# A change to a kernel

A Trainium2 kernel in raw Bass. Each change is traced through the code before it is run; then its result is given, and at the end why.

## The inputs

The reference program's inputs, by name, type and shape:

~~~text
x: float32 [2, 512, 128]
cond_1024: float32 [2, 128]
L0_cond_wi: float32 [128, 128]
L0_cond_ni: float32 [128]
L0_cond_wf: float32 [128, 128]
L0_cond_nf: float32 [128]
L0_cond_wg: float32 [128, 128]
L0_cond_ng: float32 [128]
L0_cond_wo: float32 [128, 128]
L0_cond_no_: float32 [128]
L0_cond_gn: float32 [128]
L0_cond_wm1: float32 [1024, 128]
L0_cond_nm1: float32 [128]
L0_cond_wm2: float32 [128, 512]
L0_cond_nm2: float32 [512]
L0_cond_wa0: float32 [128, 128]
L0_cond_na0: float32 [128]
L0_cond_wa1: float32 [1152, 128]
L0_cond_na1: float32 [128]
L0_cond_wa2: float32 [128, 576]
L0_cond_na2: float32 [576]
L0_cond_wa3: float32 [768, 128]
L0_cond_ba3: float32 [768]
L0_cond_na3: float32 [128]
L0_cond_wr: float32 [768]
L0_cond_wa4: float32 [768, 768]
L0_cond_ba4: float32 [768]
L0_cond_na4: float32 [768]
L1_cond_Wqkv: float32 [128, 384]
L1_cond_Wproj: float32 [128, 128]
L1_cond_bproj: float32 [128]
L1_cond_W1: float32 [128, 512]
L1_cond_b1: float32 [512]
L1_cond_W2: float32 [512, 128]
L1_cond_b2: float32 [128]
L1_cond_g1: float32 [128]
L1_cond_be1: float32 [128]
L1_cond_g2: float32 [128]
L1_cond_be2: float32 [128]
L1_cond_Wada: float32 [128, 768]
L1_cond_bada: float32 [768]
~~~

## The kernel

This version passes the check below. Parts that the changes do not touch are left out, as marked.

~~~python
from contextlib import ExitStack
import numpy as np
import concourse.bass as bass
import concourse.mybir as mybir
FP32 = mybir.dt.float32
BF16 = mybir.dt.bfloat16
ALU = mybir.AluOpType
ACT = mybir.ActivationFunctionType
AX = mybir.AxisListType
P = 128
B = 2
L = 512
D = 128
NT = L // P
H = 16
HD = D // H
MLP = 4 * D
ADA = 576
ADAC = -(-ADA // P)
OUT6 = 6 * D
OC = OUT6 // P
MAGIC = 12582912.0
CLIP = 1e-5
BF16_ONES = 1.0 + 2.0 ** -9 - 2.0 ** -16
BIG = -1e30
def _spans(*items):
    at, out = 0, {}
    for name, width in items:
        out[name] = (at, at + width)
        at += width
    return out, at
CW, CW_N = _spans(("wa0", D), ("wa1", 2 * ADA), ("wa2", ADAC * D), ("wa3", OUT6))
MW, MW_N = _spans(("wi", D), ("wf", D), ("wg", D), ("wo", D), ("wm1", 2 * MLP), ("wm2", MLP))
LW, LW_N = _spans(("Wada", OUT6), ("Wqkv", 3 * D), ("Wproj", D), ("W1", MLP), ("W2", MLP))
CR, CR_N = _spans(("c", D), ("na0", D), ("na1", D), ("na2", ADAC * P), ("na3", D), ("ba3", OUT6),
                  ("wr", OUT6), ("na4", OUT6), ("sel", 2 * P))
BR, BR_N = _spans(("ni", D), ("nf", D), ("ng", D), ("gn", D), ("no", D), ("nm1", D), ("nm2", MLP),
                  ("ba4", OUT6), ("bproj", D), ("b2", D))
CC, CC_N = _spans(("cT", B), ("g", 2), ("be", 2), ("b1", 4), ("bada", 4))
R1, R1_N = _spans(("bgate", 2 * D))
KC, KC_N = _spans(("ident", P), ("maskQ", P), ("maskK", P), ("count", 16))
W4_ROUND = (0, 1, 2, 5)
W4_STEPS = (3, 4)
MAIN = ["wi", "wf", "wg", "wo", "wm1", "wm2"]
WCOL = {n: i for i, n in enumerate(["wa0", "wa1", "wa2", "wa3", "wi", "wf", "wg", "wo", "wm1", "wm2", "wa4"])}
WCOUNT = {"wa0": D * D, "wa1": 2 * ADA * D, "wa2": D * ADA, "wa3": OUT6 * D, "wi": D * D, "wf": D * D,
          "wg": D * D, "wo": D * D, "wm1": 2 * MLP * D, "wm2": D * MLP, "wa4": OUT6 * OUT6}
Q_PART = [0, 0, 1, 1, 0, 2]
K_PART = [0, 1, 0, 1, 2, 0]
SROWS = HD * len(Q_PART)
XROWS = SROWS + 3
ROWS = P // B
HG = 4
NG = H // HG
QK_SCALE = (HD ** -0.5, 1.0)
S_ITEMS = [(0, 0, 4), (1, 0, 2), (1, 2, 2)] + [(2, j, 1) for j in range(HG)] + [(3, j, 1) for j in range(HG)]
N_GROUPS = B * NG
def _rotation():
    order = []
    for n in range(N_GROUPS + 1):
        for i in range(len(S_ITEMS)):
            if n < N_GROUPS:
                order.append((n, i))
            if i == 2 and n >= 1:
                order.append((n - 1, "maxima"))
    return {what: k for k, what in enumerate(order)}
NUMBER = _rotation()
S_BANKS = (4, 5, 7)
ATT_BANKS = (7, 2)
PROJ_BANKS = (4, 3)
XHAT_BANKS = (5, 6)
W1_BANKS = ((7, 4, 5, 0), (2, 3, 0, 2))
W2_BANKS = (1, 4)
E_OLD = {1: 3, 4: 4}
E_NEW = {7: 0, 9: 1, 10: 2}
PV_AT = {5: 0, 6: 1, 7: 3, 10: 2}
SEMAPHORES = [
    "atT_pe", "atT_ready", "at_pe", "attn_ready", "biased", "c_gate", "c_mean", "c_mm", "c_q", "c_root", "c_row",
    "c_scale", "c_ssq", "c_tr", "c_xq", "consts_set", "dq4_pe", "dve_seq", "fT_pe", "fT_ready", "g_ready",
    "gate_pe", "gated", "gelu_ready", "h_ready", "half_ready", "hrow_pe", "inv_ready", "ld_bcast", "ld_col",
# ... lines 81 to 89 left out
def build(nc, x, cond_w, wa4, cond_rows, main_w, l1_w, bcast_rows, cols, rows1, consts, out):
    with ExitStack() as ctx:
        def allocator(stack):
            return lambda name, shape, dt=FP32: stack.enter_context(nc.sbuf_tensor(name, shape, dt))
        ps = ctx.enter_context(nc.psum_tensor("ps", [P, 8 * 512], FP32))
        def bank(i, n=1):
            return ps[:, i * 512:(i + n) * 512]
        sb = allocator(ctx)
        k_f = sb("k_f", [P, KC_N])
        k_b = sb("k_b", [P, KC_N], BF16)
# ... lines 100 to 117 left out
        w2_g = sb("w2_g", [P, B, MLP])
        b2_g = sb("b2_g", [P, B, D])
        xmT = [sb(f"xmT{b}", [P, L]) for b in range(B)]
        QS = [sb(f"QS{b}", [P, H, L], BF16) for b in range(B)]
        negmax = [sb(f"negmax{i}", [P, NT, HG]) for i in range(2)]
        nmrest = sb("nmrest", [P, NT, HG])
        nmpart = [sb(f"nmpart{i}", [P, NT, 3, HG], BF16) for i in range(2)]
        nmT = [sb(f"nmT{i}", [3 * HG, L], BF16) for i in range(2)]
        pvs = [sb(f"pvs{i}", [P, L]) for i in range(2)]
        rden = [sb(f"rden{i}", [P, NT * HG, 1]) for i in range(2)]
# ... lines 128 to 180 left out
        PT = [sb("PT0", [P, 5, 1024])]
        splitting = ExitStack()
        st = allocator(splitting)
        part = [[[st(f"part{b}{i}{p}", [P, L], BF16) for p in range(3)] for i in range(2)] for b in range(B)]
        rest = [[st(f"rest{b}{i}", [P, L]) for i in range(2)] for b in range(B)]
        splitting.close()
        PT.append(sb("PT1", [P, 5, 1024]))
        KS1, KS0 = (sb(f"KS{b}", [P, H, L], BF16) for b in (1, 0))
        KS = [KS0, KS1]
        V1 = [sb(f"V1{b}", [P, NT, H, HD + 1]) for b in range(B)]
        hid = [PT[b][:, 0:2, :].rearrange("p a n -> p (a n)") for b in range(B)]
        S = {n: ctx.enter_context(nc.semaphore(n)) for n in SEMAPHORES}
        ld_cw = [ctx.enter_context(nc.semaphore(f"ld_cw{i}")) for i in range(4)]
        q_stacked, k_stacked, k_stacked_gp, nm_stacked = ([ctx.enter_context(nc.semaphore(f"{n}_stacked{i}")) for i in range(2)]
                                            for n in ("q", "k", "k_gp", "nm"))
        ld_w4 = [ctx.enter_context(nc.semaphore(f"ld_w4{i}")) for i in range(2)]
        ident = k_f[:, slice(*KC["ident"])]
        ident_b = k_b[:, slice(*KC["ident"])]
        maskq_b = k_b[:, slice(*KC["maskQ"])]
        maskk_b = k_b[:, slice(*KC["maskK"])]
        def tok(t, n=D):
            return slice(t * n, (t + 1) * n)
        def tiles(b):
            return slice(b * NT, (b + 1) * NT)
        def over_tiles(v):
            return v.unsqueeze(1).to_broadcast([P, NT, v.shape[-1]])
        def brow_of(name):
            return brow[:, slice(*BR[name])]
        def crow_of(name, n=None):
            a, z = CR[name]
            return crow[:, a:z if n is None else a + n]
        def par_of(b, i):
            return over_tiles(par[:, b, i * D:(i + 1) * D])
        def cs_of(k, i, j=1):
            return cs[:, k, i:i + j]
        def mean_of(name, p=P):
            return wmean[0:p, WCOL[name]:WCOL[name] + 1]
        def weights(name, c=None):
            a, z = (CW if name in CW else MW)[name]
            n = {"wa2": D, "wm2": D}.get(name, z - a)
            return (cwq if name in CW else mwq)[:, a + (c or 0) * n:a + (c or 0) * n + n]
        COND = [(D, 1, "na0", "wa0", D, 0), (D, 1, "na1", "wa1", 2 * ADA, 1), (ADA, ADAC, "na2", "wa2", D, 0),
                (D, 1, "na3", "wa3", OUT6, 1), (OUT6, OC, "na4", "wa4", OUT6, 0)]
        RMS = 5
        block = ctx.enter_context(nc.Block())
        K_GP = 16 * K_PART.count(0)
        K_SP = 16 * len(K_PART) - K_GP
        def stack_parts(queue, b, i, wanted=range(3)):
            k_done = k_stacked_gp[b] if wanted == (0,) else k_stacked[b]
            stack, parts, done = ((QS[b], Q_PART, q_stacked[b]), (KS[b], K_PART, k_done))[i]
            for want in wanted:
                queue.wait_ge((S["part0"], S["part1"], S["part2"])[want], 2 * b + i + 1)
                for slot in [s for s, p in enumerate(parts) if p == want]:
                    first = b * ROWS + slot * HD
                    queue.dma_start(stack[first:first + HD, :, :], part[b][i][want][:, :]).then_inc(done, 16)
        @block.sync
        def _(sp):
            sp.dma_start(crow[:, :], cond_rows).then_inc(S["ld_rows"], 16)
            for i, name in enumerate(("wa0", "wa1", "wa2", "wa3")):
                sp.dma_start(cw[:, slice(*CW[name])], cond_w[:, slice(*CW[name])]).then_inc(ld_cw[i], 16)
                if i == 0:
                    sp.dma_start(k_f[:, :], consts).then_inc(S["ld_const"], 16)
                    sp.dma_start(ccol[:, :], cols).then_inc(S["ld_col"], 16)
            sp.dma_start(xs[:, :, :], x.rearrange("p (t d) -> p t d", d=D)).then_inc(S["ld_x"], 16)
            half = OC // 2
            for i in range(2):
                sp.dma_start(w4[:, half * i:half * (i + 1), :],
                             wa4[:, half * i * OUT6:half * (i + 1) * OUT6].rearrange("p (c n) -> p c n", n=OUT6)
                             ).then_inc(ld_w4[i], 16)
            sp.dma_start(mw[:, :], main_w).then_inc(S["ld_mainw"], 16)
            sp.dma_start(brow[:, :], bcast_rows.to_broadcast([P, BR_N])).then_inc(S["ld_bcast"], 16)
            sp.dma_start(row1[:, :], rows1).then_inc(S["ld_l1"], 16)
            sp.dma_start(lw[:, :], l1_w).then_inc(S["ld_l1"], 16)
            for b in range(B):
                sp.wait_ge(S["stack_init"], B)
                stack_parts(sp, b, 0)
                sp.wait_ge(S["stack_init"], B + b + 1)
                stack_parts(sp, b, 1, (1, 2))
            for n in range(B * NG):
                b, g = divmod(n, NG)
                sp.wait_ge(S["s_used"], NUMBER[n, "maxima"] + 1)
                sp.dma_start(QS[b][b * ROWS + SROWS:b * ROWS + XROWS, g * HG:(g + 1) * HG, :],
                             nmT[n % 2][:, :]
                             ).then_inc(nm_stacked[n % 2], 16)
            for b in range(B):
                sp.wait_ge(S["y_ready"], b + 1)
                sp.dma_start(out[:, b * NT * D:(b + 1) * NT * D].rearrange("p (t d) -> p t d", d=D),
                             xs[:, tiles(b), :]).then_inc(S["stored"], 16)
            sp.wait_ge(S["stored"], 16 * B)
        @block.gpsimd
        def _(pool):
            nc.gpsimd.memset(ones[:, :], 1.0).then_inc(S["consts_set"], 1)
            nc.gpsimd.memset(mhalf[:, :], -0.5).then_inc(S["consts_set"], 1)
            nc.gpsimd.memset(cu[:, :], 0.0).then_inc(S["consts_set"], 1)
            pool.wait_ge(S["consts_set"], 3)
            def root(r, v):
                return nc.gpsimd.tensor_tensor(r, v, mhalf[0:v.shape[0], 0:v.shape[-1]], ALU.pow)
            def low(dst, src, name):
                c = WCOL[name]
                nc.gpsimd.tensor_scalar(dst, src, whalf[:, 1, c:c + 1], None, ALU.is_lt).then_inc(S["low_ready"], 1)
            def c_root(n, k):
                pool.wait_ge(S["c_mean"], n + 1)
                root(cs_of(k, 2), cs_of(k, 1)).then_inc(S["c_root"], 1)
            c_root(0, 0)
# ... lines 285 to 303 left out
            for stage in range(3):
# ... lines 305 to 311 left out
                if stage == 0:
# ... lines 313 to 322 left out
                                                ).then_inc(S["gated"], 1)
                        nc.gpsimd.tensor_tensor(b2_g[:, b, :], brow_of("b2"), gm, ALU.mult
                                                ).then_inc(S["gated"], 1)
                    for b in range(B):
                        nc.gpsimd.memset(QS[b][:, :, :].bitcast(FP32), 0.0).then_inc(S["stack_init"], 1)
            pool.wait_ge(S["m_q"], 3 * B)
            nc.gpsimd.memset(KS[0][:, :, :].bitcast(FP32), BF16_ONES).then_inc(S["stack_init"], 1)
            for b in range(B):
                pool.wait_ge(S["ln_var"], B + b + 1)
                root(rstd[:, tiles(b)], veps[:, tiles(b)]).then_inc(S["ln_root"], 1)
            for stage in range(3, 5):
                for b in range(B if stage == 3 else 0):
                    pool.wait_ge(S["mx_ready"], B + b + 1)
                    nc.gpsimd.tensor_tensor(u3[b][:, 0, :, :], mx[b][:, :, :], over_tiles(brow_of("nm1")), ALU.mult
                                            ).then_inc(S["ug_ready"], 1)
                if stage == 4:
                    for t in range(NT):
                        for b in range(B):
                            pool.wait_ge(S["prod_ready"], B * t + b + 1)
                            nc.gpsimd.tensor_tensor(uh[b][:, t, :], prod[b][t % 2][:, :], brow_of("nm2"), ALU.mult
                                                    ).then_inc(S["uh_raw"], 1)
                for b in range(B):
                    pool.wait_ge(S["m_mean"], B * stage + b + 1)
                    root(rms[b][:, stage, :], vms[b][:, stage, :]).then_inc(S["m_root"], 1)
            nc.gpsimd.memset(KS[1][:, :, :].bitcast(FP32), BF16_ONES).then_inc(S["stack_init"], 1)
            for b in range(B):
                pool.wait_ge(S["ln_var"], 2 * B + b + 1)
                root(rstd[:, tiles(b)], veps[:, tiles(b)]).then_inc(S["ln_root"], 1)
            pool.wait_ge(S["x2_ready"], B)
            pool.wait_ge(S["ln_root"], 3 * B)
            for b in range(B):
                nc.gpsimd.memset(V1[b][:, :, :, HD:HD + 1], 1.0).then_inc(S["v_ones"], 1)
                pool.wait_ge(S["stack_init"], B + b + 1)
                stack_parts(pool, b, 1, (0,))
            pool.wait_ge(S["gated"], 4 * B)
            pool.wait_ge(S["xhat_ready"], B)
            for b in range(B):
                nc.gpsimd.tensor_tensor(xs[:, tiles(b), :], xs[:, tiles(b), :], over_tiles(bproj_g[:, b, :]), ALU.add
                                        ).then_inc(S["biased"], 1)
            for b in range(B):
                pool.wait_ge(S["ln_var"], 3 * B + b + 1)
                root(rstd[:, tiles(b)], veps[:, tiles(b)]).then_inc(S["ln_root"], 1)
                pool.wait_ge(S["xhat_ready"], B + b + 1)
# ... lines 366 to 368 left out
        def _(act):
            def magnitudes(src, name, c=0):
                nc.scalar.activation(junk[:, 0:src.shape[-1]], src, ACT.Abs,
                                     accum_out=wsum[:, WCOL[name] + c:WCOL[name] + c + 1]
                                     ).then_inc(S["wsum_ready"], 1)
            def load_table(fn, i):
                nc.scalar.activation(unused[:, i:i + 1], ones[:, 0:1], fn)
# ... lines 376 to 415 left out
            def round4(c):
                nc.scalar.activation(w4[:, c, :], w4[:, c, :], ACT.Copy, bias=MAGIC, scale=winv[:, 10:11]
                                     ).then_inc(S["w4_magic"], 1)
                act.wait_ge(S["w4_magic"], W4_ROUND.index(c) + 1)
                nc.scalar.activation(w4q[:, c, :], w4[:, c, :], ACT.Copy, bias=-MAGIC).then_inc(S["w4_rounded"], 1)
# ... lines 421 to 467 left out
            def to_columns(dst, src, n):
                act.wait_ge(S["m_tr"], n + 1)
                nc.scalar.activation(dst, src, ACT.Copy, bias=-MAGIC).then_inc(S["m_xq"], 1)
# ... lines 471 to 473 left out
            def gate(b, j):
                act.wait_ge(S["m_mm"], 3 * b + j + 1)
                act.wait_ge(S["m_dq"], b + 1)
                for t in range(NT):
                    ins = nc.scalar.activation(fg[b][:, j, t, :], bank(4 * b + (3, 0, 1)[j])[:, tok(t)], ACT.Sigmoid,
                                               scale=dq[b][:, j, t:t + 1])
                ins.then_inc(S["sig_ready"], 1)
# ... lines 481 to 499 left out
            def quantise(b, stage, dst):
                act.wait_ge(S["minv_ready"], B * (stage - 1) + b + 1)
                for t in range(NT // 2, NT):
                    nc.scalar.activation(dst[:, t, :], dst[:, t, :], ACT.Copy, bias=MAGIC,
                                         scale=minv[b][:, 0, t:t + 1]
                                         ).then_inc(S["uh_ready_act" if stage == 4 else "m_q_act"], 1)
# ... lines 506 to 535 left out
            def modulate_columns(b, i):
                act.wait_ge(S["xhatT_pe"], B * i + b + 1)
                src = bank((4 * b + 1, XHAT_BANKS[b])[i])
                nc.scalar.activation(xmT[b][:, :], src, ACT.Identity, bias=scol[:, i, b:b + 1],
                                     scale=gcol[:, i, b:b + 1]).then_inc(S["xmT_ready"], 1)
            def columns_of_attention(b):
                act.wait_ge(S["atT_pe"], b + 1)
                nc.scalar.activation(xmT[b][:, :], bank(ATT_BANKS[b]), ACT.Copy).then_inc(S["atT_ready"], 1)
# ... lines 544 to 560 left out
            def exp_slot(n, s):
                if s == 0 and n >= 2:
                    act.wait_ge(S["pv_pe"], n - 1)
                if s == 0 and n == 1:
                    for b in range(B):
                        act.wait_ge(q_stacked[b], 16 * len(Q_PART))
                        act.wait_ge(k_stacked[b], K_SP)
                        act.wait_ge(k_stacked_gp[b], K_GP)
                use = 5 * n + s
                act.wait_ge(S["st_pe"], use + 1)
                nc.scalar.activation(PT[n % 2][:, s, :], bank(2 * (use % 2), 2), ACT.Exp
                                     ).then_inc(S["p_ready"], 1)
            for n in range(N_GROUPS + 3):
                if n >= 3:
# ... lines 575 to 587 left out
            def gelu(b):
                for c in range(MLP // P):
                    act.wait_ge(S["w1_pe"], 4 * b + c + 1)
                    nc.scalar.activation(hid[b][:, c * L:(c + 1) * L], bank(W1_BANKS[b][c]), ACT.Gelu,
                                         bias=ccol[:, CC["b1"][0] + c:CC["b1"][0] + c + 1]
                                         ).then_inc(S["gelu_ready"], 1)
# ... lines 594 to 597 left out
        def _(dve):
            seq = [0]
            def then(ins):
                seq[0] += 1
                ins.then_inc(S["dve_seq"], 1)
                dve.wait_ge(S["dve_seq"], seq[0])
            def later(ins):
                seq[0] += 1
                ins.then_inc(S["dve_seq"], 1)
            def settle():
                dve.wait_ge(S["dve_seq"], seq[0])
            V = nc.vector
# ... lines 610 to 622 left out
            def high(dst, src, name, lows):
                c = WCOL[name]
                if lows:
                    dve.wait_ge(S["low_ready"], lows)
                then(V.scalar_tensor_tensor(dst, src, whalf[:, 0, c:c + 1], dst, ALU.is_gt, ALU.subtract))
            def ternary(dst, src, name):
                c = WCOL[name]
                then(V.tensor_scalar(dst, src, whalf[:, 1, c:c + 1], None, ALU.is_lt))
                high(dst, src, name, 0)
            def clip4(c):
                dve.wait_ge(S["w4_rounded"], W4_ROUND.index(c) + 1)
                then(V.tensor_scalar(w4q[:, c, :], w4q[:, c, :], -1.0, 1.0, ALU.max, ALU.min))
            def high4(c):
                high(w4q[:, c, :], w4[:, c, :], "wa4", 2 + W4_STEPS.index(c) + 1)
# ... lines 637 to 647 left out
            def ln_apply(ts, n, done=None):
                dve.wait_ge(S["ln_root"], n)
                for t in ts:
                    ins = V.tensor_scalar(xhat[:, t, :], xs[:, t, :], bnmv[:, t, 0:1], rstd[:, t:t + 1],
                                          ALU.subtract, ALU.mult)
                    if done is not None and t == ts[-1]:
                        ins.then_inc(done, 1)
                    elif t == ts[-1]:
                        then(ins)
            def c_mean(k, n, i, eps):
                dve.wait_ge(S["c_ssq"], i)
                V.tensor_scalar(cs_of(k, 1), cs_of(k, 0), 1.0 / n, eps, ALU.mult, ALU.add).then_inc(S["c_mean"], 1)
# ... lines 660 to 668 left out
            def row_done(ins, i):
                ins.then_inc(S["c_row"], 1)
                dve.wait_ge(S["c_row"], i)
            def c_scale(k):
                n, chunks, _, w, _, _ = COND[k]
                V.scalar_tensor_tensor(cs_of(k, 7), cs_of(k, 5), mean_of(w, B), cs_of(k, 2), ALU.mult, ALU.mult
                                       ).then_inc(S["c_scale"], 1)
            def c_columns(k):
                chunks = COND[k][1]
                dve.wait_ge(S["c_tr"], k + 1)
                V.tensor_scalar(cxq[:, 0:chunks, :].rearrange("p c b -> p (c b)"), bank(6)[:, 0:chunks * B],
                                MAGIC, None, ALU.subtract).then_inc(S["c_xq"], 1)
# ... lines 681 to 754 left out
            def parameters(b):
                dve.wait_ge(S["c_mm"], 5 + b)
                V.scalar_tensor_tensor(par[:, b, :], bank(2 * b, 2)[:, 0:OUT6], dq4[:, b:b + 1], brow_of("ba4"),
                                       ALU.mult, ALU.add).then_inc(S["par_ready"], 1)
                dve.wait_ge(S["par_ready"], b + 1)
            def modulate(b, i):
                then(V.scalar_tensor_tensor(mx[b][:, :, :], par_of(b, i + 1), 1.0, xhat[:, tiles(b), :],
                                            ALU.add, ALU.mult))
                V.tensor_tensor(mx[b][:, :, :], mx[b][:, :, :], par_of(b, i), ALU.add).then_inc(S["mx_ready"], 1)
            def m_mean(b, stage, width=D, eps=1e-8):
                dve.wait_ge(S["m_ssq"], (B * stage + b + 1) * NT if width == D else B * NT * (stage + 1) - (B - 1 - b))
                V.tensor_scalar(vms[b][:, stage, :], ssq[b][:, stage, :], 1.0 / width, eps, ALU.mult, ALU.add
                                ).then_inc(S["m_mean"], 1)
# ... lines 768 to 779 left out
            def m_scales(b, stage, names):
                for j, name in enumerate(names):
                    ins = V.scalar_tensor_tensor(dq[b][:, j, :], stepq[b][:, j, :], mean_of(name), rms[b][:, stage, :],
                                                 ALU.mult, ALU.mult)
                ins.then_inc(S["m_dq"], 1)
                return ins
            def m_quantise(b, j, ts=range(NT)):
                for t in ts:
                    ins = V.tensor_scalar(u3[b][:, j, t, :], u3[b][:, j, t, :], minv[b][:, j, t:t + 1], MAGIC,
                                          ALU.mult, ALU.add)
                ins.then_inc(S["m_q"], 1)
# ... lines 791 to 795 left out
            def main_clip(first, end):
                cols = slice(MW[MAIN[first]][0], MW[MAIN[end - 1]][1])
                dve.wait_ge(S["main_rounded"], end)
                V.tensor_scalar(mwq[:, cols], mwq[:, cols], -1.0, 1.0, ALU.max, ALU.min).then_inc(S["main_ready"], 1)
# ... lines 800 to 822 left out
            def silu(b, j):
                for t in range(NT):
                    ins = V.scalar_tensor_tensor(fg[b][:, j, t, :], bank(4 * b + (3, 0, 1)[j])[:, tok(t)],
                                                 dq[b][:, j, t:t + 1], fg[b][:, j, t, :], ALU.mult, ALU.mult)
                then(ins)
# ... lines 828 to 870 left out
            def seq_wait(ins, done, value):
                ins.then_inc(done, 1)
                dve.wait_ge(done, value)
# ... lines 874 to 914 left out
            def gated_copies(b):
                dve.wait_ge(S["uhT_pe"], b + 1)
                for c in range(MLP // P // 2, MLP // P):
                    V.tensor_scalar(xh[b][:, c, :], bank(4 * b + c), -MAGIC, None, ALU.add
                                    ).then_inc(S["xh_ready_dve"], 1)
# ... lines 920 to 938 left out
            def row_maxima(n, i):
                qt, h0, nh = S_ITEMS[i]
                k = NUMBER[n, i]
                w = (qt + 1) * P
                dve.wait_ge(S["s_pe"], k + 1)
                V.tensor_reduce(negmax[n % 2][:, qt, h0:h0 + nh],
                                bank(S_BANKS[k % 3])[:, 0:nh * w].rearrange("p (h w) -> p h w", w=w),
                                AX.X, ALU.max, negate=True).then_inc(S["s_used"], 1)
            def split_maxima(n):
                nm, pt = negmax[n % 2], nmpart[n % 2]
                dve.wait_ge(S["s_used"], NUMBER[n, len(S_ITEMS) - 1] + 1)
                then(V.tensor_copy(pt[:, :, 0, :], nm[:, :, :]))
                then(V.tensor_tensor(nmrest[:, :, :], nm[:, :, :], pt[:, :, 0, :], ALU.subtract))
                then(V.tensor_copy(pt[:, :, 1, :], nmrest[:, :, :]))
                V.tensor_tensor(pt[:, :, 2, :], nmrest[:, :, :], pt[:, :, 1, :], ALU.subtract
                                ).then_inc(S["nm_ready"], 1)
            def copy_maxima(n):
                k = NUMBER[n, "maxima"]
                dve.wait_ge(S["s_pe"], k + 1)
                if n >= 2:
                    dve.wait_ge(nm_stacked[n % 2], 16 * (n // 2))
                V.tensor_copy(nmT[n % 2][:, :], bank(S_BANKS[k % 3])[0:3 * HG, 0:L // 2].bitcast(BF16)
                              ).then_inc(S["s_used"], 1)
            def divide(n):
                b, g = divmod(n, NG)
                dve.wait_ge(S["at_pe"], n + 1)
                src = bank(6).rearrange("p (n w) -> p n w", w=32)
                then(V.reciprocal(rden[n % 2][:, :, :], src[:, :, HD:HD + 1]))
                V.tensor_tensor(attn[b][:, :, g * HG * HD:(g + 1) * HG * HD].rearrange("p t (h d) -> p t h d", d=HD),
                                src[:, :, 0:HD].rearrange("p (t h) d -> p t h d", h=HG),
                                rden[n % 2][:, :, :].rearrange("p (t h) d -> p t h d", h=HG)
                                .to_broadcast([P, NT, HG, HD]), ALU.mult).then_inc(S["attn_ready"], 1)
            def add_attention(b):
                dve.wait_ge(S["pr_pe"], b + 1)
                dve.wait_ge(S["biased"], b + 1)
                then(V.tensor_tensor(xs[:, tiles(b), :], xs[:, tiles(b), :],
                                     bank(PROJ_BANKS[b]).rearrange("p (t d) -> p t d", d=D), ALU.add))
                ln_stats(list(range(b * NT, b * NT + NT)), 1e-5)
# ... lines 977 to 1000 left out
        def _(pe):
            T = nc.tensor
            def totals(first, n, sums):
                pe.wait_ge(S["wsum_ready"], sums)
                bk = 4 if first == 4 else 7
                T.matmul(bank(bk)[:, first:first + n], ones[:, :], wsum[:, first:first + n], start=True, stop=True
                         ).then_inc(S["wtot_pe"], 1)
            def c_transpose(k):
                pe.wait_ge(S["c_q"], k + 1)
                for c in range(COND[k][1]):
                    ins = T.transpose(bank(6)[:, c * B:(c + 1) * B], cq[:, tok(c)], ident[0:B, 0:B])
                ins.then_inc(S["c_tr"], 1)
# ... lines 1013 to 1070 left out
            def to_columns(dst, src, done):
                for t in range(NT):
                    ins = T.transpose(dst[:, tok(t)], src(t), ident)
                ins.then_inc(done, 1)
            def rows_product(b, dst, j, name, done):
                for t in range(NT):
                    ins = T.matmul(dst[:, tok(t)], xq3[b][:, j, tok(t)], weights(name), start=True, stop=True)
                ins.then_inc(done, 1)
# ... lines 1079 to 1131 left out
            def second_product(b):
                pe.wait_ge(S["xh_ready"], 2 * (b + 1))
                pe.wait_ge(S["xh_ready_dve"], 2 * (b + 1))
                for t in range(NT):
                    for c in range(MLP // P):
                        ins = T.matmul(bank(4 * b)[:, tok(t)], xh[b][:, c, tok(t)], weights("wm2", c),
                                       start=(c == 0), stop=(c == MLP // P - 1))
                ins.then_inc(S["wm2_pe"], 1)
# ... lines 1140 to 1156 left out
            def score_item(n, i):
# ... lines 1158 to 1161 left out
                if k >= 3:
                    pe.wait_ge(S["s_used"], k - 2)
                if i == 0:
                    pe.wait_ge(q_stacked[b], 16 * len(Q_PART))
                    pe.wait_ge(k_stacked[b], K_SP)
                    pe.wait_ge(k_stacked_gp[b], K_GP)
                    pe.wait_ge(S["part2"], 2 * B)
                    pe.wait_ge(S["v_ready"], B)
                    pe.wait_ge(S["v_ones"], b + 1)
                for j in range(nh):
                    h = g * HG + h0 + j
                    dst = bank(S_BANKS[k % 3])[:, j * w:(j + 1) * w]
                    T.matmul(dst, QS[b][:, h, tok(qt)], KS[b][:, h, 0:w], start=True, stop=False)
                    ins = T.matmul(dst[:, w - P:w], ident_b, maskq_b, start=False, stop=True)
                ins.then_inc(S["s_pe"], 1)
            def maxima(n):
                k = NUMBER[n, "maxima"]
                pe.wait_ge(S["s_used"], k - 2)
                pe.wait_ge(S["nm_ready"], n + 1)
                dst = bank(S_BANKS[k % 3])[0:3 * HG, 0:L // 2].bitcast(BF16)
                for t in range(NT):
                    ins = T.transpose(dst[:, tok(t)], nmpart[n % 2][:, t, :, :].rearrange("p a h -> p (a h)"), ident_b)
                ins.then_inc(S["s_pe"], 1)
            def exp_slot(n, s):
                b, g = divmod(n, NG)
                use = 5 * n + s
                if s == 0:
                    pe.wait_ge(nm_stacked[n % 2], 16 * (n // 2 + 1))
                if use >= 2:
                    pe.wait_ge(S["p_ready"], use - 1)
                ks = [(s, 0, 0), (s, 1, L), (s, 3, L + 3 * P)] if s < 4 else [(j, 2, 2 * P * j) for j in range(HG)]
                for j, kt, at in ks:
                    h = g * HG + j
                    dst = bank(2 * (use % 2), 2)[:, at:at + L - kt * P]
                    T.matmul(dst, KS[b][:, h, tok(kt)], QS[b][:, h, kt * P:L], start=True, stop=False)
                    ins = T.matmul(dst[:, 0:P], ident_b, maskk_b, start=False, stop=True)
                ins.then_inc(S["st_pe"], 1)
            def values(n, kt):
                b, g = divmod(n, NG)
                pe.wait_ge(S["p_ready"], 5 * n + (5 if kt == 2 else 4))
                if kt == 0:
                    if n:
                        pe.wait_ge(S["attn_ready"], n)
                for j in range(HG):
                    at = (0, L, 4096 + 2 * P * j, L + 3 * P)[kt] + (0 if kt == 2 else 1024 * j)
                    src = PT[n % 2][:, :, :].rearrange("p s n -> p (s n)")[:, at:at + L - kt * P]
                    ins = T.matmul(bank(6)[32 * j:32 * j + HD + 1, kt * P:L], V1[b][:, kt, g * HG + j, :], src,
                                   start=(kt == 0), stop=(kt == 2))
                if kt == 2:
                    ins.then_inc(S["pv_pe"], 1)
            def values_rows(n):
                pe.wait_ge(S["pv_ready"], n + 1)
                to_columns(bank(6), lambda t: pvs[n % 2][:, tok(t)], S["at_pe"])
            def columns_of_attention(b):
                pe.wait_ge(S["attn_ready"], NG * (b + 1))
                to_columns(bank(ATT_BANKS[b]), lambda t: attn[b][:, t, :], S["atT_pe"])
            def projection(b):
                pe.wait_ge(S["gated"], 4 * B)
                pe.wait_ge(S["atT_ready"], b + 1)
                for t in range(NT):
                    ins = T.matmul(bank(PROJ_BANKS[b])[:, tok(t)], xmT[b][:, tok(t)], wproj_g[:, b, :],
                                   start=True, stop=True)
                ins.then_inc(S["pr_pe"], 1)
            def norm_columns(b):
                pe.wait_ge(S["xhat_ready"], B + b + 1)
                to_columns(bank(XHAT_BANKS[b]), lambda t: xhat[:, b * NT + t, :], S["xhatT_pe"])
            def up(b, cs):
                pe.wait_ge(S["xmT_ready"], B + b + 1)
                a = LW["W1"][0]
                for c in cs:
                    T.matmul(bank(W1_BANKS[b][c]), lw[:, a + c * P:a + (c + 1) * P], xmT[b][:, :],
                             start=True, stop=True).then_inc(S["w1_pe"], 1)
            def down(b, t, c, dst):
                pe.wait_ge(S["gelu_ready"], 4 * b + c + 1)
                return T.matmul(dst, hid[b][:, c * L + t * P:c * L + (t + 1) * P], w2_g[:, b, c * D:(c + 1) * D],
                                start=(c == 0), stop=(c == MLP // P - 1))
# ... lines 1238 to 1275 left out
def kernel(**inputs):
# ... lines 1277 to 1281 left out
    f32 = _np.float32
    def chunks(w):
        return w.reshape(-1, P, w.shape[1]).transpose(1, 0, 2).reshape(P, -1)
    def pad(v, n):
        return _np.concatenate([v, _np.zeros((n - v.shape[0],) + v.shape[1:], v.dtype)])
    def rows2(v):
        return _np.broadcast_to(v, (B, v.shape[-1]))
    qkv = a["L1_Wqkv"].reshape(D, 3, H, HD)
    qkv = _np.concatenate([qkv[:, :2].transpose(0, 1, 3, 2).reshape(D, 2 * D), qkv[:, 2].reshape(D, D)], 1)
    sel = _np.zeros((B, B * P), f32)
    for b in range(B):
        sel[b, b * P:(b + 1) * P] = 1.0
    i = _np.arange(P)
    counts = _np.array([1.0 / WCOUNT[name] for name in WCOL] + [0.0] * (16 - len(WCOL)), f32)
    packed = {
        "x": a["x"].reshape(B * NT, P, D).transpose(1, 0, 2).reshape(P, -1),
        "cond_w": _np.concatenate([a["wa0"].T, a["wa1"].T, chunks(pad(a["wa2"].T, ADAC * P)), a["wa3"].T], 1),
        "wa4": chunks(a["wa4"].T),
        "cond_rows": _np.concatenate([a["cond_1024"], rows2(a["na0"]), rows2(a["na1"]), rows2(pad(a["na2"], ADAC * P)),
                                      rows2(a["na3"]), rows2(a["ba3"]), rows2(a["wr"]), rows2(a["na4"]), sel], 1),
        "main_w": _np.concatenate([a["wi"].T, a["wf"].T, a["wg"].T, a["wo"].T, a["wm1"].T, chunks(a["wm2"].T)], 1),
        "l1_w": _np.concatenate([a["L1_Wada"], qkv, a["L1_Wproj"], a["L1_W1"], chunks(a["L1_W2"])], 1),
        "bcast_rows": _np.concatenate([a["ni"], a["nf"], a["ng"], a["gn"], a["no_"], a["nm1"], a["nm2"], a["ba4"],
                                       a["L1_bproj"], a["L1_b2"]])[None],
        "cols": _np.concatenate([a["cond_1024"].T, _np.stack([a["L1_g1"], a["L1_g2"], a["L1_be1"], a["L1_be2"]], 1),
                                 a["L1_b1"].reshape(-1, P).T, a["L1_bada"].reshape(OC, P).T[:, [0, 1, 3, 4]]], 1),
        "rows1": _np.concatenate([a["L1_bada"][2 * D:3 * D], a["L1_bada"][5 * D:]])[None],
        "consts": _np.concatenate([_np.eye(P, dtype=f32), _np.where(i[None] > i[:, None], f32(BIG), f32(0)),
                                   _np.where(i[:, None] > i[None], f32(BIG), f32(0)),
                                   _np.broadcast_to(counts, (P, 16))], 1),
    }
    nc = _bacc.Bacc("TRN2", target_bir_lowering=False, num_devices=1)
    arrays, args = {}, []
    for name, v in packed.items():
        v = _np.ascontiguousarray(v)
        arrays[f"in_{name}"] = v
        args.append(nc.dram_tensor(f"in_{name}", v.shape, _mybir.dt.from_np(v.dtype), kind="ExternalInput").ap())
    args.append(nc.dram_tensor("out_rows", (P, B * NT * D), FP32, kind="ExternalOutput").ap())
# ... lines 1320 to 1324 left out
~~~

## The check

Each version is built for the chip and then run in the instruction-level simulator with its race detector on. The run must end, and the outputs must be finite and agree with the reference within bounds. A version can fail by a data race, a semaphore race, a deadlock, NaN or inf, wrong values, a read of memory that it has not written, or a refusal by the build. The simulator fills memory that was never written with NaN and refuses most reads of bytes that still belong to an earlier tile.

## Change 1, to the kernel above

~~~diff
--- before.py
+++ after.py
@@ -38,7 +38,8 @@
                   ("ba4", OUT6), ("bproj", D), ("b2", D))
 CC, CC_N = _spans(("cT", B), ("g", 2), ("be", 2), ("b1", 4), ("bada", 4))
 R1, R1_N = _spans(("bgate", 2 * D))
-KC, KC_N = _spans(("ident", P), ("maskQ", P), ("maskK", P), ("count", 16))
+KC, KC_N = _spans(("ident", P), ("pickLo", P), ("pickHi", P), ("maskQlo", P), ("maskQhi", P // 2),
+                  ("maskKlo", P // 2), ("maskKhi", P), ("count", 16))
 W4_ROUND = (0, 1, 2, 5)
 W4_STEPS = (3, 4)
 MAIN = ["wi", "wf", "wg", "wo", "wm1", "wm2"]
@@ -49,11 +50,12 @@
 K_PART = [0, 1, 0, 1, 2, 0]
 SROWS = HD * len(Q_PART)
 XROWS = SROWS + 3
-ROWS = P // B
+ROWS = P // 2
 HG = 4
 NG = H // HG
+HH = H // 2
 QK_SCALE = (HD ** -0.5, 1.0)
-S_ITEMS = [(0, 0, 4), (1, 0, 2), (1, 2, 2)] + [(2, j, 1) for j in range(HG)] + [(3, j, 1) for j in range(HG)]
+S_ITEMS = [(0, 0, 2), (0, 2, 2), (1, 0, 2), (1, 2, 2)] + [(qt, j, 1) for qt in (2, 3) for j in (0, 2, 1, 3)]
 N_GROUPS = B * NG
 def _rotation():
     order = []
@@ -72,8 +74,9 @@
 W1_BANKS = ((7, 4, 5, 0), (2, 3, 0, 2))
 W2_BANKS = (1, 4)
 E_OLD = {1: 3, 4: 4}
-E_NEW = {7: 0, 9: 1, 10: 2}
+E_NEW = {7: 0, 9: 1, 11: 2}
 PV_AT = {5: 0, 6: 1, 7: 3, 10: 2}
+PV_SLOTS = {0: 2, 1: 4, 3: 4, 2: 5}
 SEMAPHORES = [
     "atT_pe", "atT_ready", "at_pe", "attn_ready", "biased", "c_gate", "c_mean", "c_mm", "c_q", "c_root", "c_row",
     "c_scale", "c_ssq", "c_tr", "c_xq", "consts_set", "dq4_pe", "dve_seq", "fT_pe", "fT_ready", "g_ready",
@@ -118,10 +121,11 @@
         w2_g = sb("w2_g", [P, B, MLP])
         b2_g = sb("b2_g", [P, B, D])
         xmT = [sb(f"xmT{b}", [P, L]) for b in range(B)]
-        QS = [sb(f"QS{b}", [P, H, L], BF16) for b in range(B)]
+        QS = [sb(f"QS{b}", [P, HH, L], BF16) for b in range(B)]
+        KS = [sb(f"KS{b}", [P, HH, L], BF16) for b in range(B)]
         negmax = [sb(f"negmax{i}", [P, NT, HG]) for i in range(2)]
         nmrest = sb("nmrest", [P, NT, HG])
-        nmpart = [sb(f"nmpart{i}", [P, NT, 3, HG], BF16) for i in range(2)]
+        nmpart = [sb(f"nmpart{i}", [P, NT, 2, 3, HG // 2], BF16) for i in range(2)]
         nmT = [sb(f"nmT{i}", [3 * HG, L], BF16) for i in range(2)]
         pvs = [sb(f"pvs{i}", [P, L]) for i in range(2)]
         rden = [sb(f"rden{i}", [P, NT * HG, 1]) for i in range(2)]
@@ -185,8 +189,6 @@
         rest = [[st(f"rest{b}{i}", [P, L]) for i in range(2)] for b in range(B)]
         splitting.close()
         PT.append(sb("PT1", [P, 5, 1024]))
-        KS1, KS0 = (sb(f"KS{b}", [P, H, L], BF16) for b in (1, 0))
-        KS = [KS0, KS1]
         V1 = [sb(f"V1{b}", [P, NT, H, HD + 1]) for b in range(B)]
         hid = [PT[b][:, 0:2, :].rearrange("p a n -> p (a n)") for b in range(B)]
         S = {n: ctx.enter_context(nc.semaphore(n)) for n in SEMAPHORES}
@@ -196,8 +198,13 @@
         ld_w4 = [ctx.enter_context(nc.semaphore(f"ld_w4{i}")) for i in range(2)]
         ident = k_f[:, slice(*KC["ident"])]
         ident_b = k_b[:, slice(*KC["ident"])]
-        maskq_b = k_b[:, slice(*KC["maskQ"])]
-        maskk_b = k_b[:, slice(*KC["maskK"])]
+        def k_of(name, rows):
+            return k_b[rows, slice(*KC[name])]
+        def half_rows(j, n=ROWS):
+            first = j // 2 * ROWS
+            return slice(first, first + n)
+        def slot_head(g, j):
+            return g * 2 + j % 2
         def tok(t, n=D):
             return slice(t * n, (t + 1) * n)
         def tiles(b):
@@ -223,16 +230,18 @@
                 (D, 1, "na3", "wa3", OUT6, 1), (OUT6, OC, "na4", "wa4", OUT6, 0)]
         RMS = 5
         block = ctx.enter_context(nc.Block())
-        K_GP = 16 * K_PART.count(0)
-        K_SP = 16 * len(K_PART) - K_GP
+        K_GP = 16 * 2 * K_PART.count(0)
+        K_SP = 16 * 2 * len(K_PART) - K_GP
         def stack_parts(queue, b, i, wanted=range(3)):
             k_done = k_stacked_gp[b] if wanted == (0,) else k_stacked[b]
             stack, parts, done = ((QS[b], Q_PART, q_stacked[b]), (KS[b], K_PART, k_done))[i]
             for want in wanted:
                 queue.wait_ge((S["part0"], S["part1"], S["part2"])[want], 2 * b + i + 1)
                 for slot in [s for s, p in enumerate(parts) if p == want]:
-                    first = b * ROWS + slot * HD
-                    queue.dma_start(stack[first:first + HD, :, :], part[b][i][want][:, :]).then_inc(done, 16)
+                    for half in range(2):
+                        first = half * ROWS + slot * HD
+                        queue.dma_start(stack[first:first + HD, :, :], part[b][i][want][half * ROWS:(half + 1) * ROWS, :]
+                                        ).then_inc(done, 16)
         @block.sync
         def _(sp):
             sp.dma_start(crow[:, :], cond_rows).then_inc(S["ld_rows"], 16)
@@ -251,17 +260,17 @@
             sp.dma_start(brow[:, :], bcast_rows.to_broadcast([P, BR_N])).then_inc(S["ld_bcast"], 16)
             sp.dma_start(row1[:, :], rows1).then_inc(S["ld_l1"], 16)
             sp.dma_start(lw[:, :], l1_w).then_inc(S["ld_l1"], 16)
-            for b in range(B):
-                sp.wait_ge(S["stack_init"], B)
+            sp.wait_ge(S["stack_init"], B)
+            for b in range(B):
                 stack_parts(sp, b, 0)
-                sp.wait_ge(S["stack_init"], B + b + 1)
                 stack_parts(sp, b, 1, (1, 2))
             for n in range(B * NG):
                 b, g = divmod(n, NG)
                 sp.wait_ge(S["s_used"], NUMBER[n, "maxima"] + 1)
-                sp.dma_start(QS[b][b * ROWS + SROWS:b * ROWS + XROWS, g * HG:(g + 1) * HG, :],
-                             nmT[n % 2][:, :]
-                             ).then_inc(nm_stacked[n % 2], 16)
+                for half in range(2):
+                    sp.dma_start(QS[b][half * ROWS + SROWS:half * ROWS + XROWS, 2 * g:2 * g + 2, :],
+                                 nmT[n % 2][half * 3 * HG // 2:(half + 1) * 3 * HG // 2, :]
+                                 ).then_inc(nm_stacked[n % 2], 16)
             for b in range(B):
                 sp.wait_ge(S["y_ready"], b + 1)
                 sp.dma_start(out[:, b * NT * D:(b + 1) * NT * D].rearrange("p (t d) -> p t d", d=D),
@@ -272,6 +281,8 @@
             nc.gpsimd.memset(ones[:, :], 1.0).then_inc(S["consts_set"], 1)
             nc.gpsimd.memset(mhalf[:, :], -0.5).then_inc(S["consts_set"], 1)
             nc.gpsimd.memset(cu[:, :], 0.0).then_inc(S["consts_set"], 1)
+            for b in range(B):
+                nc.gpsimd.memset(KS[b][:, :, :].bitcast(FP32), BF16_ONES).then_inc(S["stack_init"], 1)
             pool.wait_ge(S["consts_set"], 3)
             def root(r, v):
                 return nc.gpsimd.tensor_tensor(r, v, mhalf[0:v.shape[0], 0:v.shape[-1]], ALU.pow)
@@ -323,10 +334,6 @@
                                                 ).then_inc(S["gated"], 1)
                         nc.gpsimd.tensor_tensor(b2_g[:, b, :], brow_of("b2"), gm, ALU.mult
                                                 ).then_inc(S["gated"], 1)
-                    for b in range(B):
-                        nc.gpsimd.memset(QS[b][:, :, :].bitcast(FP32), 0.0).then_inc(S["stack_init"], 1)
-            pool.wait_ge(S["m_q"], 3 * B)
-            nc.gpsimd.memset(KS[0][:, :, :].bitcast(FP32), BF16_ONES).then_inc(S["stack_init"], 1)
             for b in range(B):
                 pool.wait_ge(S["ln_var"], B + b + 1)
                 root(rstd[:, tiles(b)], veps[:, tiles(b)]).then_inc(S["ln_root"], 1)
@@ -344,7 +351,6 @@
                 for b in range(B):
                     pool.wait_ge(S["m_mean"], B * stage + b + 1)
                     root(rms[b][:, stage, :], vms[b][:, stage, :]).then_inc(S["m_root"], 1)
-            nc.gpsimd.memset(KS[1][:, :, :].bitcast(FP32), BF16_ONES).then_inc(S["stack_init"], 1)
             for b in range(B):
                 pool.wait_ge(S["ln_var"], 2 * B + b + 1)
                 root(rstd[:, tiles(b)], veps[:, tiles(b)]).then_inc(S["ln_root"], 1)
@@ -352,7 +358,7 @@
             pool.wait_ge(S["ln_root"], 3 * B)
             for b in range(B):
                 nc.gpsimd.memset(V1[b][:, :, :, HD:HD + 1], 1.0).then_inc(S["v_ones"], 1)
-                pool.wait_ge(S["stack_init"], B + b + 1)
+                pool.wait_ge(S["stack_init"], B)
                 stack_parts(pool, b, 1, (0,))
             pool.wait_ge(S["gated"], 4 * B)
             pool.wait_ge(S["xhat_ready"], B)
@@ -945,18 +951,20 @@
                                 bank(S_BANKS[k % 3])[:, 0:nh * w].rearrange("p (h w) -> p h w", w=w),
                                 AX.X, ALU.max, negate=True).then_inc(S["s_used"], 1)
             def split_maxima(n):
-                nm, pt = negmax[n % 2], nmpart[n % 2]
+                nm = negmax[n % 2][:, :, :].rearrange("p t (a h) -> p t a h", a=2)
+                left = nmrest[:, :, :].rearrange("p t (a h) -> p t a h", a=2)
+                pt = nmpart[n % 2]
                 dve.wait_ge(S["s_used"], NUMBER[n, len(S_ITEMS) - 1] + 1)
-                then(V.tensor_copy(pt[:, :, 0, :], nm[:, :, :]))
-                then(V.tensor_tensor(nmrest[:, :, :], nm[:, :, :], pt[:, :, 0, :], ALU.subtract))
-                then(V.tensor_copy(pt[:, :, 1, :], nmrest[:, :, :]))
-                V.tensor_tensor(pt[:, :, 2, :], nmrest[:, :, :], pt[:, :, 1, :], ALU.subtract
+                then(V.tensor_copy(pt[:, :, :, 0, :], nm))
+                then(V.tensor_tensor(left, nm, pt[:, :, :, 0, :], ALU.subtract))
+                then(V.tensor_copy(pt[:, :, :, 1, :], left))
+                V.tensor_tensor(pt[:, :, :, 2, :], left, pt[:, :, :, 1, :], ALU.subtract
                                 ).then_inc(S["nm_ready"], 1)
             def copy_maxima(n):
                 k = NUMBER[n, "maxima"]
                 dve.wait_ge(S["s_pe"], k + 1)
                 if n >= 2:
-                    dve.wait_ge(nm_stacked[n % 2], 16 * (n // 2))
+                    dve.wait_ge(nm_stacked[n % 2], 32 * (n // 2))
                 V.tensor_copy(nmT[n % 2][:, :], bank(S_BANKS[k % 3])[0:3 * HG, 0:L // 2].bitcast(BF16)
                               ).then_inc(S["s_used"], 1)
             def divide(n):
@@ -1169,10 +1177,12 @@
                     pe.wait_ge(S["v_ready"], B)
                     pe.wait_ge(S["v_ones"], b + 1)
                 for j in range(nh):
-                    h = g * HG + h0 + j
+                    h = slot_head(g, h0 + j)
                     dst = bank(S_BANKS[k % 3])[:, j * w:(j + 1) * w]
-                    T.matmul(dst, QS[b][:, h, tok(qt)], KS[b][:, h, 0:w], start=True, stop=False)
-                    ins = T.matmul(dst[:, w - P:w], ident_b, maskq_b, start=False, stop=True)
+                    rows, r = half_rows(h0, SROWS), half_rows(h0)
+                    T.matmul(dst, QS[b][rows, h, tok(qt)], KS[b][rows, h, 0:w], start=True, stop=False)
+                    T.matmul(dst[:, w - P:w], k_of("pickLo", r), k_of("maskQlo", r), start=False, stop=False)
+                    ins = T.matmul(dst[:, w - P // 2:w], k_of("pickHi", r), k_of("maskQhi", r), start=False, stop=True)
                 ins.then_inc(S["s_pe"], 1)
             def maxima(n):
                 k = NUMBER[n, "maxima"]
@@ -1180,31 +1190,43 @@
                 pe.wait_ge(S["nm_ready"], n + 1)
                 dst = bank(S_BANKS[k % 3])[0:3 * HG, 0:L // 2].bitcast(BF16)
                 for t in range(NT):
-                    ins = T.transpose(dst[:, tok(t)], nmpart[n % 2][:, t, :, :].rearrange("p a h -> p (a h)"), ident_b)
+                    ins = T.transpose(dst[:, tok(t)], nmpart[n % 2][:, t, :, :, :].rearrange("p a c h -> p (a c h)"), ident_b)
                 ins.then_inc(S["s_pe"], 1)
+            def p_at(j, kt):
+                half, low = divmod(j, 2)
+                if kt == 2:
+                    return 4, half * L + low * 2 * P
+                return low if kt == 0 else 2 + low, half * L + (3 * P if kt == 3 else 0)
             def exp_slot(n, s):
                 b, g = divmod(n, NG)
                 use = 5 * n + s
                 if s == 0:
-                    pe.wait_ge(nm_stacked[n % 2], 16 * (n // 2 + 1))
+                    pe.wait_ge(nm_stacked[n % 2], 32 * (n // 2 + 1))
                 if use >= 2:
                     pe.wait_ge(S["p_ready"], use - 1)
-                ks = [(s, 0, 0), (s, 1, L), (s, 3, L + 3 * P)] if s < 4 else [(j, 2, 2 * P * j) for j in range(HG)]
-                for j, kt, at in ks:
-                    h = g * HG + j
-                    dst = bank(2 * (use % 2), 2)[:, at:at + L - kt * P]
-                    T.matmul(dst, KS[b][:, h, tok(kt)], QS[b][:, h, kt * P:L], start=True, stop=False)
-                    ins = T.matmul(dst[:, 0:P], ident_b, maskk_b, start=False, stop=True)
+                pairs = {0: [(0, 0)], 1: [(1, 0)], 2: [(0, 1), (0, 3)], 3: [(1, 1), (1, 3)], 4: [(0, 2), (1, 2)]}[s]
+                for low, kt in pairs:
+                    dsts = [bank(2 * (use % 2) + half)[:, p_at(2 * half + low, kt)[1] % L:][:, 0:L - kt * P] for half in range(2)]
+                    h = slot_head(g, low)
+                    for half in range(2):
+                        rows = half_rows(2 * half, XROWS)
+                        T.matmul(dsts[half], KS[b][rows, h, tok(kt)], QS[b][rows, h, kt * P:L], start=True, stop=False)
+                    for half in range(2):
+                        r = half_rows(2 * half)
+                        T.matmul(dsts[half][:, 0:P // 2], k_of("pickLo", r), k_of("maskKlo", r), start=False, stop=False)
+                    for half in range(2):
+                        r = half_rows(2 * half)
+                        ins = T.matmul(dsts[half][:, 0:P], k_of("pickHi", r), k_of("maskKhi", r), start=False, stop=True)
                 ins.then_inc(S["st_pe"], 1)
             def values(n, kt):
                 b, g = divmod(n, NG)
-                pe.wait_ge(S["p_ready"], 5 * n + (5 if kt == 2 else 4))
+                pe.wait_ge(S["p_ready"], 5 * n + PV_SLOTS[kt])
                 if kt == 0:
                     if n:
                         pe.wait_ge(S["attn_ready"], n)
                 for j in range(HG):
-                    at = (0, L, 4096 + 2 * P * j, L + 3 * P)[kt] + (0 if kt == 2 else 1024 * j)
-                    src = PT[n % 2][:, :, :].rearrange("p s n -> p (s n)")[:, at:at + L - kt * P]
+                    s, at = p_at(j, kt)
+                    src = PT[n % 2][:, s, at:at + L - kt * P]
                     ins = T.matmul(bank(6)[32 * j:32 * j + HD + 1, kt * P:L], V1[b][:, kt, g * HG + j, :], src,
                                    start=(kt == 0), stop=(kt == 2))
                 if kt == 2:
@@ -1287,11 +1309,18 @@
     def rows2(v):
         return _np.broadcast_to(v, (B, v.shape[-1]))
     qkv = a["L1_Wqkv"].reshape(D, 3, H, HD)
-    qkv = _np.concatenate([qkv[:, :2].transpose(0, 1, 3, 2).reshape(D, 2 * D), qkv[:, 2].reshape(D, D)], 1)
+    qk = qkv[:, :2].reshape(D, 2, 2, HH, HD).transpose(0, 1, 2, 4, 3).reshape(D, 2 * D)
+    heads = [half * HH + 2 * g + low for g in range(NG) for half in range(2) for low in range(2)]
+    qkv = _np.concatenate([qk, qkv[:, 2][:, heads].reshape(D, D)], 1)
+    wproj = a["L1_Wproj"].reshape(H, HD, D)[heads].reshape(D, D)
     sel = _np.zeros((B, B * P), f32)
     for b in range(B):
         sel[b, b * P:(b + 1) * P] = 1.0
     i = _np.arange(P)
+    lo, hi = i % (P // 2), P // 2 + i % (P // 2)
+    eye = _np.eye(P, dtype=f32)
+    mask_q = _np.where(i[None] > i[:, None], f32(BIG), f32(0))
+    mask_k = _np.where(i[:, None] > i[None], f32(BIG), f32(0))
     counts = _np.array([1.0 / WCOUNT[name] for name in WCOL] + [0.0] * (16 - len(WCOL)), f32)
     packed = {
         "x": a["x"].reshape(B * NT, P, D).transpose(1, 0, 2).reshape(P, -1),
@@ -1300,15 +1329,14 @@
         "cond_rows": _np.concatenate([a["cond_1024"], rows2(a["na0"]), rows2(a["na1"]), rows2(pad(a["na2"], ADAC * P)),
                                       rows2(a["na3"]), rows2(a["ba3"]), rows2(a["wr"]), rows2(a["na4"]), sel], 1),
         "main_w": _np.concatenate([a["wi"].T, a["wf"].T, a["wg"].T, a["wo"].T, a["wm1"].T, chunks(a["wm2"].T)], 1),
-        "l1_w": _np.concatenate([a["L1_Wada"], qkv, a["L1_Wproj"], a["L1_W1"], chunks(a["L1_W2"])], 1),
+        "l1_w": _np.concatenate([a["L1_Wada"], qkv, wproj, a["L1_W1"], chunks(a["L1_W2"])], 1),
         "bcast_rows": _np.concatenate([a["ni"], a["nf"], a["ng"], a["gn"], a["no_"], a["nm1"], a["nm2"], a["ba4"],
                                        a["L1_bproj"], a["L1_b2"]])[None],
         "cols": _np.concatenate([a["cond_1024"].T, _np.stack([a["L1_g1"], a["L1_g2"], a["L1_be1"], a["L1_be2"]], 1),
                                  a["L1_b1"].reshape(-1, P).T, a["L1_bada"].reshape(OC, P).T[:, [0, 1, 3, 4]]], 1),
         "rows1": _np.concatenate([a["L1_bada"][2 * D:3 * D], a["L1_bada"][5 * D:]])[None],
-        "consts": _np.concatenate([_np.eye(P, dtype=f32), _np.where(i[None] > i[:, None], f32(BIG), f32(0)),
-                                   _np.where(i[:, None] > i[None], f32(BIG), f32(0)),
-                                   _np.broadcast_to(counts, (P, 16))], 1),
+        "consts": _np.concatenate([eye, eye[lo], eye[hi], mask_q[lo], mask_q[hi][:, P // 2:], mask_k[lo][:, :P // 2],
+                                   mask_k[hi], _np.broadcast_to(counts, (P, 16))], 1),
     }
     nc = _bacc.Bacc("TRN2", target_bir_lowering=False, num_devices=1)
     arrays, args = {}, []
~~~

### Trace

1. Hunks in order.
- `KC`: the constants grow from 400 to 784 columns, affecting `k_f` and `k_b`.
- `ROWS` stays 64, `HH = 8`. `S_ITEMS` goes from 11 to 12, `E_NEW` moves 10 to 11, and `PV_SLOTS` is new.
- `QS` is halved to [128, 8, 512] bf16. `KS` is halved and moves from after `PT1` to beside `QS`. `nmpart` gains an axis.
- `k_of`, `half_rows` and `slot_head` are new. `K_GP` and `K_SP` double.
- `stack_parts` issues two DMAs per slot, on `q_stacked`, `k_stacked`, `k_stacked_gp`.
- `sp`: one `stack_init` wait, and two nm DMAs per group.
- `pool`: the `KS` memsets move to the top and the `QS` memsets are gone.
- `split_maxima` and `copy_maxima`: new views, and a 32-step wait.
- `score_item`, `maxima`, `exp_slot`, `values`: half-row products, picked masks and PT addresses.
- Host: head permutation for q, k, v and proj, plus new masks.

2. Space. Before: `QS` 32 KiB in the main region and `KS` 32 KiB late. Now: 16 + 16 KiB in the main region. `k_f` adds 1536 B and `k_b` adds 768 B, so the main region grows 2304 B. The late region loses 32 KiB. The temporaries of lines 128 to 180 are left out, so no total can be formed.

3. Do the early `KS` memsets hit somebody else's bytes? `KS` is now allocated by `sb` beside `QS`, before the temporaries, and stays live. The removed `pool.wait_ge(S["m_q"], 3 * B)` guarded the old overlapping place and is not needed for these bytes. `V1` slides into the start of old `KS1`. It is 2304 B per batch, 4608 B in all, inside those 16 KiB. Its ones are written after `pool.wait_ge(S["x2_ready"], B)`, later than the old `KS1` memset. The value writes are not printed.

4. Is unwritten `QS` read, now that the zero memset is gone? Stacked slots cover rows 0..47 and 64..111. The nm DMAs cover 48..50 and 112..114. Scores read `half_rows(h0, SROWS)`, 48 rows, and exp reads `half_rows(2 * half, XROWS)`, 51 rows. Rows 51..63 and 115..127 are never read. `KS` rows 48..50 hold ones from the memset. Coverage is complete, provided the DMAs have landed.

5. `stack_init` now reaches 2. The waits are `sp.wait_ge(S["stack_init"], B)` and the same on `pool`, both 2. No printed wait for 3 or 4 remains.

6. Layout. The host columns for q and k are (half, d, head), so partition `half*64 + d*8 + hh` of a part feeds row `half*64 + slot*8 + d`, head `hh`. The source is 64 x 512 elements and the destination 8 x 8 x 512, which are equal. `heads` orders V as (g, half, low), so `g * HG + j` with j = 2*half + low matches `slot_head(g, j)`. `wproj` rows use the same permutation.

7. Masks. For a score tile, `pickLo` rows i select output i%64 and `maskQlo` supplies mask rows 0..63 over 128 columns. `pickHi` supplies outputs 64..127, masked only in columns 64..127, which is `dst[:, w - P // 2:w]`. For exp, keys 0..63 mask only queries below 64, and keys 64..127 use all 128 columns. Widths 128, 128, 128, 128, 64, 64, 128, 16 match the concatenation.

8. PSUM. In `exp_slot`, half 0 uses bank 2*(use%2) and half 1 the next bank, so two row tiles never target one bank within a slot. Slot 2 places kt 1 at 0..383 and kt 3 at 384..511. Slot 4 uses 0..255 and 256..511. kt 3's `start=True` comes after kt 1's masks, so the cleared bits harm no open group. A score item keeps to one half, because (qt, h0, 2) has h0 of 0 or 2. Consecutive items change bank by `k % 3`, and reuse waits on `s_used` k-2.

9. `values`: kt 0 reads slots 0 and 1, with `PV_SLOTS[0]` = 2. kt 1 and 3 read slots up to 3, with 4. kt 2 reads slot 4, with 5. For j = 3, kt = 2, `p_at` gives slot 4, offset 512 + 256 = 768, length 256, ending at 1024. This agrees with where exp writes bank 1 of the pair.

10. nm path. `nmpart` transposes to rows a*6 + c*2 + h. Half 1 takes rows 6..11 into 112..114, heads 2g and 2g+1. Each group now adds 32 to `nm_stacked[n % 2]`. PE waits 32 for n = 0, 64 for n = 2, 128 for n = 6, and DVE waits `32 * (n // 2)`. Each wait takes every increment issued so far, and group n+2's DMAs come only after DVE's wait on group n.

11. Stack counts. For one b, K on `pool` has 3 slots x 2 = 6 DMAs = 96, and `K_GP` = 96. K on `sp` is the other 3 slots, 96, and `K_SP` = 96. Q has 6 slots x 2 halves = 12 DMAs, so `q_stacked[b]` ends at 192. The waits are still `pe.wait_ge(q_stacked[b], 16 * len(Q_PART))` in `score_item` and `act.wait_ge(q_stacked[b], 16 * len(Q_PART))` in `exp_slot`. 16 * 6 is 96, and the diff touches neither.

12. Does another line cover the missing 96? PE also waits `k_stacked[b]` at `K_SP`, for DMAs issued later on the same `sp` queue. The Trainium skill (DMA: Bandwidth & Descriptors) says completion is not FIFO per issuing engine, and that two DMAs through one engine are not ordered. The K count therefore says nothing about Q. `part2` at 2 * B only says the sources are written. No nm wait precedes `score_item(0, 0)`. `S["v_ready"]` and `S["v_ones"]` concern V. Nothing printed closes it.

13. What the wait at 96 admits. Part 0 sends slots 0, 1, 4 (6 DMAs), then part 1 sends 4 and part 2 sends 2. All may be in flight together, with only source waits between them. Partial completions of any of the 12 can add up to 96, and the same skill page describes a shared semaphore filling from a later DMA's early engines. The wait can be met by different increments, and the remaining increments are unordered with it. The following matmul then reads `QS` rows, slot 5 for instance, whose write nothing orders before it. That is a data race behind the semaphore race. The passing code waited for the full count, and splits `ld_w4` and `ld_cw` wherever single DMAs may be waited for.

14. Weighing. Layout, masks, PSUM and the nm counts hold. The one fault is the half-count wait on `q_stacked`. It is met at PE's wait, before the `QS` read, so an ambiguous semaphore wait ranks first and a data race on `QS` second. A pass is possible only if completion on one queue is treated as ordered. The forecast is a semaphore race.

Verdict before the run: it fails with a semaphore race (chance of passing: 13 in 100).

### Result

The version failed with a semaphore race.

~~~text
SemaphoreRace: PE (I-2085) waits for semaphore $206 q_stacked0 >= 96, which can be met by SP (I-68) (incremented it to 16), SP (I-69) (incremented it to 32), SP (I-70) (incremented it to 48), SP (I-71) (incremented it to 64), SP (I-72) (incremented it to 80), SP (I-73) (incremented it to 96) and also by SP (I-71) (incremented it to 64), SP (I-72) (incremented it to 80), SP (I-73) (incremented it to 96), SP (I-75) (incremented it to 112), SP (I-76) (incremented it to 128), SP (I-77) (incremented it to 144): on hardware the wait may pass after either.
~~~

## Trying a fix

Step 11 found it and step 13 ranked it: `q_stacked0` climbs past 96 to 192, yet PE (I-2085) waits for 96, so increments of SP (I-75) to SP (I-77) can stand in. ACT's twin wait in `exp_slot` has the same half count; both need `32 * len(Q_PART)`.

~~~diff
--- before.py
+++ after.py
@@ -570,5 +570,5 @@
                 if s == 0 and n == 1:
                     for b in range(B):
-                        act.wait_ge(q_stacked[b], 16 * len(Q_PART))
+                        act.wait_ge(q_stacked[b], 32 * len(Q_PART))
                         act.wait_ge(k_stacked[b], K_SP)
                         act.wait_ge(k_stacked_gp[b], K_GP)
@@ -1171,5 +1171,5 @@
                     pe.wait_ge(S["s_used"], k - 2)
                 if i == 0:
-                    pe.wait_ge(q_stacked[b], 16 * len(Q_PART))
+                    pe.wait_ge(q_stacked[b], 32 * len(Q_PART))
                     pe.wait_ge(k_stacked[b], K_SP)
                     pe.wait_ge(k_stacked_gp[b], K_GP)
~~~

At 192 each wait takes every increment of the twelve Q copies of its batch, so no other set can meet it. `sp` issues all twelve before the nm loop and none waits on a score, so no deadlock follows. The K counts of 96 and the nm counts in steps of 32 already match their issues. What remains is a fault that the first one hid, in the moved `V1`, the row-half products or a left-out line. A pass is expected. Chance of passing: 86 in 100.

The patched version passed the check.

The pass confirms that waiting for the full count ends the semaphore race, and it ran into no deadlock or second fault; the patched version was not run on a chip. The patch cures the fault and gives up nothing of the change. The ACT hunk was not tested alone. "step 13 ranked it" is off: step 14 ranks the faults, and step 13 describes what the half count admits.

## Why change 1 failed

The rule is in the message: a wait that different sets of increments can meet does not show which of them came. The Trainium skill (DMA: Bandwidth & Descriptors) adds that a partial count does not tell which bytes have landed. Before the change, one DMA per slot made the same count the full total.

Harm on a chip is unclear. The wait alone lets PE go on with half the transfers counted. PE then waits for all of `k_stacked[b]`, raised by later SP DMAs of the same shape. The page says each increment lands after every earlier write of its SDMA engine. If all use the same engines, Q has landed by then. The page makes that likely: it takes the number of engines from the shapes and gives an SP DMA the lowest-numbered ones. The shapes as the instructions carry them are not printed.

The trace in hindsight. The forecast before the run was right, and step 11 decided it. Its K counts recount correctly, as does step 13's split of 6, 4 and 2 DMAs.

Step 12 goes too far with "The K count therefore says nothing about Q". An increment follows every earlier write of its own SDMA engine, so K's full count covers Q on every engine they share. Step 13's "nothing orders" and its data race rest on that; the run stopped at the semaphore race and showed no data race.

The patched version's pass settles, for the simulator, the doubts over space, masks, PSUM and nm counts. Steps 2 and 3 rested partly on left-out lines.

To carry over. When a change adds increments to a semaphore, as by splitting one DMA into several, recount them and compare every wait on that semaphore, on each engine, with the new full total. A wait may stop short of the total, as most of the `nm_stacked` waits do, where each increment that it leaves out is ordered after the wait or after the increments that it counted.
